# A change to a kernel

A Trainium2 kernel in raw Bass. Each change is traced through the code before it is run; then its result is given, and at the end why.

## The inputs

From the reference program:

~~~python
kernel_name = 'mk_lm_tower_d1_tok_ids1024_r4_1a863f'
~~~

The reference program's inputs, by name, type and shape:

~~~text
x: int32 [4, 512]
L0_tok_v: float32 [512, 1]
L0_tok_Wk: float32 [256, 256]
L0_tok_Wq: float32 [256, 256]
L0_tok_Wv: float32 [256, 256]
L0_attn_qkv_w: float32 [768, 256]
L0_attn_qkv_b: float32 [768]
L0_attn_out_w: float32 [256, 256]
L0_attn_out_b: float32 [256]
L0_ffn_W1: float32 [1024, 256]
L0_ffn_b1: float32 [1024]
L0_ffn_W2: float32 [256, 1024]
L0_ffn_b2: float32 [256]
L0_ffn_scale: float32 []
~~~

## The kernel

This version passes the check below. Parts that the changes do not touch are left out, as marked.

~~~python
from contextlib import ExitStack
from itertools import islice
import numpy as np
import concourse.bass as bass
from concourse import mybir
F32 = mybir.dt.float32
F32R = mybir.dt.float32r
I32 = mybir.dt.int32
ALU = mybir.AluOpType
ACT = mybir.ActivationFunctionType
AX = mybir.AxisListType
P = 128
B, T = 4, 512
D = 256
HID = 1024
HEADS, HD = 16, 16
NT = T // P
ND = D // P
NH = HID // P
GH = 4
NG = HEADS // GH
GR = GH * HD
VW = 32
MAXROW = 96
STK = MAXROW + 2
SLOTS = 3
LEAD = 24
EARLY = 3
WIDE = 44
GELUS = 4
EPS = 1e-5
PROBS = 3
RING = 2
def tower_kernel(nc, A):
    ctx = ExitStack()
    with ctx:
        def sb(name, shape, dt=F32):
            return ctx.enter_context(nc.sbuf_tensor(name, shape, dt))
        def sem(name):
            return ctx.enter_context(nc.semaphore(name))
        one_r = sb("one_r", [P, P], F32R)
        ident = one_r[:, :].bitcast(F32)
        causal = sb("causal", [P, P])
        iota_free = sb("iota_free", [P, D])
        row_id = sb("row_id", [P, ND])
        minus_half = sb("minus_half", [P, NT])
        toep = [sb(f"toep_{c}", [P, T], F32R) for c in "hl"]
        g_mat = [sb(f"g_mat_{c}", [P, ND, D], F32R) for c in "hl"]
        wvT = [sb(f"wvT_{c}", [P, ND, D], F32R) for c in "hl"]
        wqkvT = [sb(f"wqkvT_{c}", [P, ND, 3 * D], F32R) for c in "hl"]
        woT = [sb(f"woT_{c}", [P, ND, D], F32R) for c in "hl"]
        qk_bias = sb("qk_bias", [P, 4])
        v_bias = sb("v_bias", [P, D])
        out_bias = sb("out_bias", [P, D])
        b1_col = sb("b1_col", [P, NH])
        b2_row = sb("b2_row", [P, D])
        scale = sb("scale", [P, 1])
        idx_row = sb("idx_row", [P, T], I32)
        idx_col_i = sb("idx_col_i", [P, (B + 1) * NT], I32)
        idx_col = sb("idx_col", [P, (B + 1) * NT])
        onehot = sb("onehot", [P, NT, D], F32R)
        onehotT = sb("onehotT", [P, ND, T], F32R)
        pool_a = sb("pool_a", [P, 8192], F32R)
        tok = sb("tok", [P, NT, D])
        tok_n = sb("tok_n", [P, NT, D])
        qk = [sb(f"qk_{c}", [P, 4, T], F32R) for c in "hl"]
        h = sb("h", [P, NT, D])
        xn = sb("xn", [P, NT, D])
        xT = [sb(f"xT_{c}", [P, ND, T], F32R) for c in "hl"]
        stats = sb("stats", [P, NT, 6])
        mean_var = sb("mean_var", [P, NT, 2])
        var_eps = sb("var_eps", [P, NT])
        rstd = sb("rstd", [P, NT])
        shift = sb("shift", [P, NT])
        table_switch = sb("table_switch", [P, 1])
        k_stack = sb("k_stack", [P, SLOTS, GH * T], F32R)
        q_stack = sb("q_stack", [P, SLOTS, GH * T], F32R)
        v_ext = sb("v_ext", [P, NT, HEADS, VW])
        probs = sb("probs", [P, PROBS * GH * T])
        row_max = sb("row_max", [P, 2, GH * NT])
        neg_max = [sb(f"neg_max_{c}", [GH * NT, 2, P], F32R) for c in "hl"]
        attT = sb("attT", [P, T])
        inv_sum = sb("inv_sum", [P, NT, GH])
        odd_scaled = sb("odd_scaled", [P, ND, 8])
        hidT = [sb(f"hidT_{c}", [P, RING, T], F32R) for c in "hl"]
        def cut(pool, at, *shape):
            n = int(np.prod(shape))
            names = " ".join(f"d{i}" for i in range(len(shape)))
            sizes = {f"d{i}": s for i, s in enumerate(shape[1:], 1)}
            v = pool[:, at:at + n]
            return v if len(shape) == 1 else v.rearrange(f"p ({names}) -> p {names}", **sizes)
        mixT = xT
        qgT = [hidT[c][:, 0:ND, :] for c in range(2)]
        ev = cut(pool_a, 2560, NT, 2, D)
        tri = [k * T - P * (k * (k - 1) // 2) for k in range(NT)]
        att = [cut(pool_a, 0, 1280), cut(pool_a, 1280, 1280)]
        w1_now = [cut(pool_a, 0, ND, HID), cut(pool_a, 2048, ND, HID)]
        w2_now = [cut(pool_a, 4096, NH, D), cut(pool_a, 6144, NH, D)]
        probs_ring = probs[:, :].rearrange("p (s h n) -> p s h n", s=PROBS, h=GH)
        w1_full = probs[:, 2048:4096].rearrange("p (j n) -> p j n", j=ND)
        w2_full = probs[:, 4096:6144].rearrange("p (k n) -> p k n", k=NH)
        gelu = probs[:, 0:2048].rearrange("p (k n) -> p k n", k=GELUS)
        ident_made = attT[:, 0:P]
        rows = [hidT[c][:, 0, 0:D] for c in range(2)]
        wstage = probs[:, :]
        def pb(name, shape):
            return ctx.enter_context(nc.psum_tensor(name, shape, F32))
        bank = [pb(f"bank{n}", [P, T])[:, :] for n in range(8)]
        QG, EV, MIX = (0, 1, 2, 3), (0, 1, 2, 3), (0, 1)
        ATT_FIRST, TOK_FIRST = (2, 3, 0, 1), (2, 3, 0, 1)
        ATT, TOK = (4, 4, 4, 4), (7, 5, 6, 4)
        TOK_ORDER = (2, 3, 0, 1)
        TURN, QK, V = ((2, 3), (4, 5), (2, 3)), (4, 5, 2, 3), (2, 3)
        ODD, SUM, UP = 4, (0, 1, 6, 7), (2, 3, 4, 5)
        def max_bank(n):
            return (4 if n < LEAD else 3) + n % 3
        def scoresT_bank(n):
            return n % 3 if n < WIDE else (2, 0, 1, 3, 5)[(n - WIDE) % 5]
        idx_in = sem("idx_in")
        cols_in = sem("cols_in")
        small_loaded = sem("small_loaded")
        w_loaded = [sem(f"w_loaded{i}") for i in range(4)]
        consts = sem("consts")
        split_h, split_l = sem("split_h"), sem("split_l")
        g_made, g_split_h = sem("g_made"), sem("g_split_h")
        v_set, stacks_set = sem("v_set"), sem("stacks_set")
        idx_ready = sem("idx_ready")
        S = {n: sem(n) for n in (
            "onehot_made", "qg_sum", "mix_sum", "ev_sum", "qg_made", "mix_h", "mix_l", "ev_made",
            "att_sum", "att_masked", "att_h", "att_l", "tok_sum", "tok_made",
            "tok_eps", "tok_rstd", "tok_normed", "h_eps", "h_rstd", "h_normed", "h_shift", "rest_normed", "turned", "xT_h", "xT_l", "rows_h", "rows_l", "odd_turned", "odd_made",
            "qk_sum", "qk_h", "qk_l", "v_sum", "v_made",
            "scores", "reduced", "max_turned", "max_h", "max_l",
            "scoresT", "exped", "pv_done", "attT_made", "att_turned", "recip", "att_out",
            "bias_added", "proj_sum", "resid", "b2_added", "bcast",
            "w1_made", "w1_h", "w1_l", "w2_made", "w2_h", "w2_l",
            "hid_sum", "gelu_made", "hid_h", "hid_l", "hid_used", "out_made")}
        stack_in = [sem(f"stack_in{g}") for g in range(NG)]
        max_in = [sem(f"max_in{g}") for g in range(NG)]
        w1_in, w2_in = sem("w1_in"), sem("w2_in")
        h_free = sem("h_free")
        def seq_waits(eng, b, ahead=0):
            def wait(name, k):
                eng.wait_ge(S[name], b * COUNT[name] + (ahead * COUNT[name] + k))
            return wait
        COUNT = dict(
            onehot_made=6, qg_sum=4, mix_sum=2, ev_sum=4, qg_made=4, mix_h=2, mix_l=2, ev_made=4,
            att_sum=4, att_masked=4, att_h=4, att_l=4, tok_sum=4, tok_made=4,
            tok_eps=1, tok_rstd=1, tok_normed=4, h_eps=2, h_rstd=2, h_normed=1, h_shift=1, rest_normed=3, turned=6, xT_h=6, xT_l=6, rows_h=1, rows_l=1, odd_turned=1, odd_made=1,
            qk_sum=4, qk_h=4, qk_l=4, v_sum=2, v_made=4,
            scores=64, reduced=64, max_turned=4, max_h=4, max_l=4,
            scoresT=64, exped=64, pv_done=16, attT_made=4, att_turned=4, recip=4, att_out=4,
            bias_added=4, proj_sum=4, resid=4, b2_added=4, bcast=4,
            w1_made=4, w1_h=4, w1_l=4, w2_made=2, w2_h=2, w2_l=2,
            hid_sum=8, gelu_made=8, hid_h=8, hid_l=8, hid_used=8, out_made=4)
        def f32(ap):
            return ap.bitcast(F32)
        SPLITS = [(toep, 0, T, 0), (wvT, T, ND * D, 0), (wqkvT, 1024, ND * 3 * D, 1), (woT, 2560, ND * D, 1)]
        def flat(t):
            v = t[:]
            return v if len(v.shape) == 2 else v.rearrange("p a b -> p (a b)")
# ... lines 162 to 187 left out
            def k_rows(g):
                for slot, part in enumerate((0, 1, 0)):
                    sp.dma_start(f32(k_stack[HD * slot:HD * (slot + 1), g % SLOTS, :]),
                                 f32(qk[part][GR * (g % 2):GR * (g % 2 + 1), 2 + g // 2, :])).then_inc(stack_in[g], 16)
            def q_rows(g):
                for slot, part in enumerate((0, 0, 1)):
                    sp.dma_start(f32(q_stack[HD * slot:HD * (slot + 1), g % SLOTS, :]),
                                 f32(qk[part][GR * (g % 2):GR * (g % 2 + 1), g // 2, :])).then_inc(stack_in[g], 16)
            def first_stacks(wait):
                wait("qk_h", 1)
                wait("qk_l", 1)
                k_rows(0)
                wait("qk_h", 2)
                wait("qk_l", 2)
                q_rows(0)
                k_rows(1)
                q_rows(1)
# ... lines 205 to 207 left out
                def stack_max(g):
                    wait("max_h", g + 1)
                    wait("max_l", g + 1)
                    for part in range(2):
                        sp.dma_start(f32(q_stack[MAXROW + part:MAXROW + part + 1, g % SLOTS, :]),
                                     f32(neg_max[part][:, g % 2, :])).then_inc(max_in[g], 16)
# ... lines 214 to 227 left out
                wait("pv_done", NG * NT - PROBS + 1)
                sp.dma_start(w1_full, A["w1T"]).then_inc(w1_in, 16)
                wait("pv_done", NG * NT - PROBS + 2)
                sp.dma_start(w2_full, A["w2T"]).then_inc(w2_in, 16)
                if more:
                    first_stacks(seq_waits(sp, b, 1))
                for i in range(NT):
                    wait("out_made", i + 1)
                    sp.dma_start(A["out"][b, P * i:P * (i + 1), :], h[:, i, :]).then_inc(h_free, 16)
            with sp.Fori(0, B - 1) as b:
                sequence(b, True)
            sequence(B - 1, False)
            sp.wait_ge(h_free, 64 * B + 1)
        @block.gpsimd
        def _(pool):
            pool.memset(ident_made, 0.0).then_inc(consts, 1)
            pool.memset(causal[:, :], 1.0).then_inc(consts, 1)
            pool.memset(minus_half[:, :], -0.5).then_inc(consts, 1)
            pool.iota(iota_free[:, :], [[1, D]], base=0, channel_multiplier=0,
                      allow_small_or_imprecise_dtypes=True).then_inc(consts, 1)
            pool.iota(row_id[:, :], [[P, ND]], base=0, channel_multiplier=1,
                      allow_small_or_imprecise_dtypes=True).then_inc(consts, 1)
            pool.wait_ge(consts, 5)
            pool.affine_select(out=ident_made, in_=ident_made, compare_op=ALU.not_equal, fill=1.0,
                               base=0, pattern=[[-1, P]], channel_multiplier=1).then_inc(consts, 1)
            pool.affine_select(out=causal[:, :], in_=causal[:, :], compare_op=ALU.is_ge, fill=0.0,
                               base=0, pattern=[[1, P]], channel_multiplier=-1).then_inc(consts, 1)
            pool.wait_ge(consts, 6)
            pool.tensor_scalar(one_r[:, :], ident_made, 1.0, 0.0, ALU.mult, ALU.add).then_inc(consts, 1)
            for n, (dst, at, width, load) in enumerate(SPLITS):
                pool.wait_ge(w_loaded[load], 32)
                pool.tensor_scalar(flat(dst[0]), wstage[:, at:at + width], 1.0, 0.0, ALU.mult, ALU.add)\
                    .then_inc(split_h, 1)
            pool.memset(v_ext[:, :, :, HD:VW], 0.0).then_inc(v_set, 1)
            pool.wait_ge(v_set, 1)
            pool.memset(v_ext[:, :, :, HD:HD + 1], 1.0).then_inc(v_set, 1)
            pool.memset(f32(q_stack[0:MAXROW, :, :]), 0.0).then_inc(stacks_set, 1)
            pool.memset(f32(k_stack[0:STK, :, :]), 1.0).then_inc(stacks_set, 1)
            pool.wait_ge(small_loaded, 16 * 6)
            def inverse_std(wait, norm, part, first, last):
                wait(f"{norm}_eps", part + 1)
                pool.tensor_tensor(rstd[:, first:last], var_eps[:, first:last], minus_half[:, first:last], ALU.pow)\
                    .then_inc(S[f"{norm}_rstd"], 1)
            inverse_std(seq_waits(pool, 0), "tok", 0, 0, NT)
            def sequence(b, more):
                wait = seq_waits(pool, b)
                pool.wait_ge(h_free, b * 64 + 1)
                for i in range(NT):
                    wait("tok_made", i + 1)
                    pool.tensor_tensor(h[:, i, :], tok[:, i, :], out_bias[:, :], ALU.add)\
                        .then_inc(S["bias_added"], 1)
                inverse_std(wait, "h", 0, 0, 1)
                inverse_std(wait, "h", 1, 1, NT)
                for i in range(4):
                    wait("w1_h", i + 1)
                    cols = slice(D * i, D * (i + 1))
                    pool.tensor_tensor(w1_now[1][:, :, cols], w1_full[:, :, cols], f32(w1_now[0][:, :, cols]),
                                       ALU.subtract).then_inc(S["w1_l"], 1)
                if more:
                    inverse_std(seq_waits(pool, b, 1), "tok", 0, 0, NT)
                wait("h_normed", 1)
                wait("rest_normed", NT - 1)
                for i in range(NT):
                    pool.tensor_tensor(h[:, i, :], h[:, i, :], b2_row[:, :], ALU.add)\
                        .then_inc(S["b2_added"], 1)
            with pool.Fori(0, B - 1) as b:
                sequence(b, True)
            sequence(B - 1, False)
        @block.scalar
        def _(act):
            for j in range(ND):
                act.wait_ge(g_made, j + 1)
                act.activation(g_mat[0][:, j, :], bank[j][:, 0:D], ACT.Copy).then_inc(g_split_h, 1)
            def tok_operands(wait):
                for j in range(ND):
                    for part in range(2):
                        wait("qg_sum", 2 * j + part + 1)
                        act.activation(qgT[part][:, j, :], bank[QG[2 * j + part]], ACT.Copy).then_inc(S["qg_made"], 1)
                for i in range(NT):
                    wait("ev_sum", i + 1)
                    act.activation(ev[:, i, :, :], bank[EV[i]], ACT.Copy).then_inc(S["ev_made"], 1)
            def mix_high(wait, j):
                wait("mix_sum", j + 1)
                act.activation(mixT[0][:, j, :], bank[MIX[j]], ACT.Copy).then_inc(S["mix_h"], 1)
            def tok_out(wait, n, i, banks):
                wait("tok_sum", n + 1)
                act.activation(tok[:, i, :], bank[banks[i]][:, 0:D], ACT.Copy, bias=0.001)\
                    .then_inc(S["tok_made"], 1)
            def turned_high(wait, n, j):
                wait("turned", ND * n + j + 1)
                act.activation(xT[0][:, j, :], bank[TURN[n][j]], ACT.Copy).then_inc(S["xT_h"], 1)
            def qk_high(wait, n):
                f = (2, 0, 3, 1)[n]
                wait("qk_sum", n + 1)
                act.activation(qk[0][:, f, :], bank[QK[n]], ACT.Identity, bias=qk_bias[:, f:f + 1])\
                    .then_inc(S["qk_h"], 1)
            first = seq_waits(act, 0)
            tok_operands(first)
            for j in range(ND):
                mix_high(first, j)
            for i in range(NT):
                tok_out(first, i, i, TOK_FIRST)
            for j in range(ND):
                turned_high(first, 0, j)
            act.wait_ge(small_loaded, 16 * 6)
            for n in range(4):
                qk_high(first, n)
            def sequence(b, more):
                wait, wait_next = seq_waits(act, b), seq_waits(act, b, 1)
                def max_high(g):
                    wait("max_turned", g + 1)
                    act.activation(neg_max[0][:, g % 2, :], bank[7][0:GH * NT, 0:P], ACT.Copy, scale=-1.0)\
                        .then_inc(S["max_h"], 1)
                if more:
                    tok_operands(wait_next)
                max_high(0)
                if more:
                    for j in range(ND):
                        mix_high(wait_next, j)
                for s in range(NG * NT):
                    g, kb = s // NT, s % NT
                    for i in range(GH):
                        n = GH * s + i
                        wait("scoresT", n + 1)
                        if s >= PROBS and i == 0:
                            wait("pv_done", s - PROBS + 1)
                        act.activation(probs_ring[:, s % PROBS, i, :], bank[scoresT_bank(n)], ACT.Exp,
                                       scale=float(HD) ** -0.5).then_inc(S["exped"], 1)
                        if i == 1 and kb == 2 and g + 1 < NG:
                            max_high(g + 1)
                        if i == 1 and kb == 1 and g >= 1:
                            wait("pv_done", NT * g)
                            act.activation(attT[:, :], bank[6], ACT.Copy).then_inc(S["attT_made"], 1)
                turned_high(wait, 1, 0)
                wait("pv_done", NT * NG)
                act.activation(attT[:, :], bank[6], ACT.Copy).then_inc(S["attT_made"], 1)
                act.activation(table_switch[:, 0:1], minus_half[:, 0:1], ACT.Gelu)
                turned_high(wait, 1, 1)
                if more:
                    wait("bias_added", NT)
                    for n, i in enumerate(TOK_ORDER):
                        tok_out(wait_next, n, i, TOK)
                wait("h_normed", 1)
                act.activation(rows[0], xn[:, 0, :], ACT.Copy).then_inc(S["rows_h"], 1)
                wait("h_rstd", 2)
                wait("h_shift", 1)
                for i in range(1, NT):
                    act.activation(xn[:, i, :], h[:, i, :], ACT.Identity, scale=rstd[:, i:i + 1],
                                   bias=shift[:, i:i + 1]).then_inc(S["rest_normed"], 1)
                for j in range(ND):
                    turned_high(wait, 2, j)
                def w1_high(i):
                    wait("w1_made", i + 1)
                    cols = slice(D * i, D * (i + 1))
                    act.activation(w1_now[0][:, :, cols], w1_full[:, :, cols], ACT.Copy).then_inc(S["w1_h"], 1)
                w1_high(0)
                w1_high(1)
                def w2_high(j):
                    wait("w2_made", j + 1)
                    act.activation(w2_now[0][:, j::ND, :], w2_full[:, j::ND, :], ACT.Copy).then_inc(S["w2_h"], 1)
                def hidden_high(k):
                    if k >= RING:
                        wait("hid_used", k - RING + 1)
                    act.wait_ge(S["gelu_made"], b * NH + k + 1)
                    act.activation(hidT[0][:, k % RING, :], gelu[:, k % GELUS, :], ACT.Copy).then_inc(S["hid_h"], 1)
                for k in range(NH):
                    wait("hid_sum", k + 1)
                    if k >= GELUS:
                        wait("hid_l", k - GELUS + 1)
                    act.activation(gelu[:, k % GELUS, :], bank[UP[k % 4]], ACT.Gelu, bias=b1_col[:, k:k + 1])\
                        .then_inc(S["gelu_made"], 1)
                    if more and k == NH - 1:
                        for j in range(ND):
                            turned_high(wait_next, 0, j)
                    if k:
                        hidden_high(k - 1)
                    if k < ND:
                        w2_high(k)
                        w1_high(2 + k)
                hidden_high(NH - 1)
                if more:
                    for n in range(4):
                        qk_high(wait_next, n)
                        if n == 1:
                            act.activation(table_switch[:, 0:1], minus_half[:, 0:1], ACT.Exp)
            with act.Fori(0, B - 1) as b:
                sequence(b, True)
            sequence(B - 1, False)
        @block.vector
        def _(dve):
            def one_hot(step, seq):
                if step < ND:
                    dve.tensor_scalar(onehotT[:, step, :], idx_row[:, :],
                                      row_id[:, step:step + 1], None, ALU.is_equal).then_inc(S["onehot_made"], 1)
                else:
                    i = step - ND
                    dve.tensor_scalar(onehot[:, i, :], iota_free[:, :], idx_col[:, bass.ds(seq * NT + i, 1)], None,
                                      ALU.is_equal).then_inc(S["onehot_made"], 1)
            dve.wait_ge(cols_in, 16)
            dve.tensor_copy(idx_col[:, :], idx_col_i[:, :]).then_inc(idx_ready, 1)
            dve.wait_ge(idx_in, 16)
            dve.wait_ge(consts, 8)
            dve.wait_ge(idx_ready, 1)
            for step in range(6):
                one_hot(step, 0)
            def weight_low(n):
                dst, at, width, _ = SPLITS[n]
                dve.wait_ge(split_h, n + 1)
                dve.tensor_tensor(flat(dst[1]), wstage[:, at:at + width], f32(flat(dst[0])), ALU.subtract)\
                    .then_inc(split_l, 1)
            for j in range(ND):
                dve.wait_ge(g_split_h, j + 1)
                dve.tensor_tensor(g_mat[1][:, j, :], bank[j][:, 0:D], f32(g_mat[0][:, j, :]), ALU.subtract)\
                    .then_inc(split_l, 1)
            for n in (0, 1):
                weight_low(n)
            def mix_low(wait, j):
                wait("mix_h", j + 1)
                dve.tensor_tensor(mixT[1][:, j, :], bank[MIX[j]], f32(mixT[0][:, j, :]), ALU.subtract)\
                    .then_inc(S["mix_l"], 1)
            def att_split(wait, k, banks):
                wait("att_sum", k + 1)
                diag = bank[banks[k]][:, P * k:P * (k + 1)]
                dve.tensor_tensor(diag, diag, causal[:, :], ALU.mult).then_inc(S["att_masked"], 1)
                cols = slice(tri[k], tri[k] + T - P * k)
                wait("att_masked", k + 1)
                dve.tensor_copy(att[0][:, cols], bank[banks[k]][:, P * k:T]).then_inc(S["att_h"], 1)
                wait("att_h", k + 1)
                dve.tensor_tensor(att[1][:, cols], bank[banks[k]][:, P * k:T], f32(att[0][:, cols]),
                                  ALU.subtract).then_inc(S["att_l"], 1)
            def row_stats(wait, src, made, i):
                wait(made, i + 1)
                dve.bn_stats(stats[:, i, :], src[:, i, :])
            def variance(norm, first, last):
                dve.drain()
                for i in range(first, last):
                    dve.bn_aggr(mean_var[:, i, :], stats[:, i, :])
                dve.drain()
                dve.tensor_scalar(var_eps[:, first:last], mean_var[:, first:last, 1], EPS, None, ALU.add)\
                    .then_inc(S[f"{norm}_eps"], 1)
            def apply_norm(wait, dst, src, norm, part, first, last):
                wait(f"{norm}_rstd", part + 1)
                for i in range(first, last):
                    dve.tensor_scalar(dst[:, i, :], src[:, i, :], mean_var[:, i, 0:1], rstd[:, i:i + 1],
                                      ALU.subtract, ALU.mult).then_inc(S[f"{norm}_normed"], 1)
            def turned_low(wait, n, j):
                wait("xT_h", ND * n + j + 1)
                dve.tensor_tensor(xT[1][:, j, :], bank[TURN[n][j]], f32(xT[0][:, j, :]),
                                  ALU.subtract).then_inc(S["xT_l"], 1)
            def qk_low(wait, n):
                f = (2, 0, 3, 1)[n]
                wait("qk_h", n + 1)
                dve.scalar_tensor_tensor(out=qk[1][:, f, :], in0=bank[QK[n]],
                                         scalar=qk_bias[:, f:f + 1], in1=f32(qk[0][:, f, :]),
                                         op0=ALU.add, op1=ALU.subtract).then_inc(S["qk_l"], 1)
            def values(wait, i):
                wait("v_sum", i // 2 + 1)
                dve.tensor_tensor(
                    v_ext[:, i, :, 0:HD],
                    bank[V[i // 2]][:, D * (i % 2):D * (i % 2 + 1)].rearrange("p (h d) -> p h d", d=HD),
                    v_bias[:, :].rearrange("p (h d) -> p h d", d=HD), ALU.add).then_inc(S["v_made"], 1)
            def max_of(wait, n):
                g = n // (GH * NT)
                at = n % (GH * NT)
                wait("scores", n + 1)
                dve.reduce_max(row_max[:, g % 2, at:at + 1], bank[max_bank(n)], axis=AX.X)\
                    .then_inc(S["reduced"], 1)
# ... lines 495 to 520 left out
            def sequence(b, more):
                wait, wait_next = seq_waits(dve, b), seq_waits(dve, b, 1)
                def max_low(g):
                    wait("max_h", g + 1)
                    dve.scalar_tensor_tensor(out=neg_max[1][:, g % 2, :], in0=bank[7][0:GH * NT, 0:P], scalar=-1.0,
                                             in1=f32(neg_max[0][:, g % 2, :]), op0=ALU.mult, op1=ALU.subtract)\
                        .then_inc(S["max_l"], 1)
                def normalise(g):
                    wait("att_turned", g + 1)
                    o = bank[7].rearrange("p (n h w) -> p n h w", n=NT, h=GH)
                    dve.reciprocal(inv_sum[:, :, :], o[:, :, :, HD]).then_inc(S["recip"], 1)
                    wait("recip", g + 1)
                    dve.tensor_tensor(
                        xn[:, :, GR * g:GR * (g + 1)].rearrange("p n (h d) -> p n h d", h=GH), o[:, :, :, 0:HD],
                        inv_sum[:, :, :].unsqueeze(3).broadcast_to([P, NT, GH, HD]), ALU.mult)\
                        .then_inc(S["att_out"], 1)
                MG = GH * NT
                for n in range(EARLY, MG + 5):
                    max_of(wait, n)
                    if n == MG + 1:
                        max_low(0)
                    if more and n >= MG + 3:
                        mix_low(wait_next, n - MG - 3)
                for n in range(MG + 5, NG * MG):
                    max_of(wait, n)
                    if n % MG == 2 and n > 2 * MG:
                        max_low(n // MG - 1)
                    if n == 3 * MG - 1:
# ... lines 549 to 579 left out
                def w1_fold(i):
                    wait("bcast", i // 2 + 1)
                    for j in range(ND):
                        last = dve.scalar_tensor_tensor(
                            out=w1_full[:, j, D * i:D * (i + 1)], in0=bank[6 + i // 2][:, D * (i % 2):D * (i % 2 + 1)],
                            scalar=odd_scaled[:, j, i:i + 1], in1=w1_full[:, j, D * i:D * (i + 1)],
                            op0=ALU.mult, op1=ALU.add)
                    last.then_inc(S["w1_made"], 1)
                def w2_fold(j):
                    for i in range(4):
                        wait("bcast", 2 + i // 2 + 1)
                        last = dve.scalar_tensor_tensor(
                            out=w2_full[:, j::ND, 64 * i:64 * (i + 1)],
                            in0=bank[i // 2][:, D * (i % 2):D * (i % 2 + 1)].rearrange("p (q r) -> p r q", r=4),
                            scalar=odd_scaled[:, j, 4 + i:5 + i], in1=w2_full[:, j::ND, 64 * i:64 * (i + 1)],
                            op0=ALU.mult, op1=ALU.add)
                    last.then_inc(S["w2_made"], 1)
                def w2_low(j):
                    wait("w2_h", j + 1)
                    dve.tensor_tensor(w2_now[1][:, j::ND, :], w2_full[:, j::ND, :], f32(w2_now[0][:, j::ND, :]),
                                      ALU.subtract).then_inc(S["w2_l"], 1)
# ... lines 601 to 612 left out
                for k in range(NH):
                    if k == 1:
                        w2_low(1)
                    if more and k == 3:
                        wait_next("tok_made", NT)
                        for i in range(NT):
                            dve.bn_stats(stats[:, i, :], tok[:, i, :])
                        variance("tok", 0, NT)
                    if more and k == 4:
                        apply_norm(wait_next, tok_n, tok, "tok", 0, 0, NT)
                    if more and k >= 5:
                        one_hot(2 * (k - 5), b + 2)
                        one_hot(2 * (k - 5) + 1, b + 2)
                    if more and k == NH - 2:
                        for j in range(ND):
                            turned_low(wait_next, 0, j)
# ... lines 629 to 652 left out
        def _(pe):
            def split_product(out, lhs, rhs, inner):
                passes = [(k, a, c) for k in range(inner) for a, c in ((0, 0), (0, 1), (1, 0))]
                for n, (k, a, c) in enumerate(passes):
                    last = pe.matmul(out, lhs(a, k), rhs(c, k), start=(n == 0), stop=(n == len(passes) - 1))
                return last
# ... lines 659 to 666 left out
            def qg_product(j, part):
                for k in range(ND):
                    last = pe.matmul(bank[QG[2 * j + part]], g_mat[part][:, k, P * j:P * (j + 1)],
                                     onehotT[:, k, :], start=(k == 0), stop=(k == ND - 1))
                last.then_inc(S["qg_sum"], 1)
            def mix_product(wait, j):
                wait("ev_made", j + 1)
                for part in range(2):
                    for k in range(NT):
                        last = pe.matmul(bank[MIX[j]][:, P * k:T], onehot[:, k, P * j:P * (j + 1)],
                                         toep[part][:, 0:T - P * k], start=(part == 0 and k == 0),
                                         stop=(part == 1 and k == NT - 1))
                last.then_inc(S["mix_sum"], 1)
            def ev_product(wait, i):
                wait("qg_made", i + 1)
                for part in range(2):
                    for k in range(ND):
                        last = pe.matmul(bank[EV[i]][:, D * part:D * (part + 1)],
                                         onehotT[:, k, P * i:P * (i + 1)], wvT[part][:, k, :],
                                         start=(k == 0), stop=(k == ND - 1))
                last.then_inc(S["ev_sum"], 1)
            def att_product(wait, k, banks):
                wait("mix_l", ND)
                split_product(bank[banks[k]][:, P * k:T], lambda a, j: mixT[a][:, j, P * k:P * (k + 1)],
                              lambda c, j: qgT[c][:, j, P * k:T], ND).then_inc(S["att_sum"], 1)
            def tok_product(wait, i, banks):
                wait("att_l", i + 1)
                split_product(bank[banks[i]][:, 0:D],
                              lambda a, k: att[a][:, tri[k] + P * (i - k):tri[k] + P * (i - k + 1)],
                              lambda c, k: ev[:, k, c, :], i + 1).then_inc(S["tok_sum"], 1)
# ... lines 697 to 702 left out
                    qg_product(j, part)
            for i in range(NT):
                ev_product(first, i)
            for j in range(ND):
                mix_product(first, j)
            first("ev_made", NT)
            for k in range(NT):
                att_product(first, k, ATT_FIRST)
            for i in range(NT):
                tok_product(first, i, TOK_FIRST)
            def turn(n, src, j, wait_block=None):
                for i in range(NT):
                    if wait_block:
                        wait_block(i)
                    last = pe.transpose(bank[TURN[n][j]][:, P * i:P * (i + 1)],
                                        src[:, i, P * j:P * (j + 1)], ident[:, :])
                last.then_inc(S["turned"], 1)
            def value_products():
                for i in range(NT):
                    last = split_product(bank[V[i // 2]][:, D * (i % 2):D * (i % 2 + 1)],
                                         lambda a, k: xT[a][:, k, P * i:P * (i + 1)],
                                         lambda c, k: wqkvT[c][:, k, 2 * D:3 * D], ND)
                    if i % 2:
                        last.then_inc(S["v_sum"], 1)
            def qk_product(wait, n):
                f = (2, 0, 3, 1)[n]
                if n >= 2:
                    wait("v_made", 2 * n - 2)
                split_product(bank[QK[n]], lambda a, k: wqkvT[a][:, k, P * f:P * (f + 1)],
                              lambda c, k: xT[c][:, k, :], ND).then_inc(S["qk_sum"], 1)
            def scores_for_max(b, ahead, n):
                g, hd, i = n // (GH * NT), n // NT % GH, n % NT
                if n >= 3:
                    seq_waits(pe, b, ahead)("reduced", n - 2)
                if n % (GH * NT) == 0:
                    pe.wait_ge(stack_in[g], b * 96 + (ahead * 96 + 96))
                at = T * hd
                pe.matmul(bank[max_bank(n)], q_stack[0:80, g % SLOTS, at + P * i:at + P * (i + 1)],
                          k_stack[0:80, g % SLOTS, at:at + T], start=True, stop=True).then_inc(S["scores"], 1)
            first("tok_normed", NT)
            for j in range(ND):
                turn(0, tok_n, j)
            pe.wait_ge(split_l, ND + 3)
            pe.wait_ge(v_set, 2)
            first("xT_h", ND)
            first("xT_l", ND)
            for n in (0, 1):
                qk_product(first, n)
            value_products()
            for n in range(EARLY):
                if n < 2:
                    qk_product(first, 2 + n)
                scores_for_max(0, 0, n)
            pe.wait_ge(split_l, ND + len(SPLITS))
            def sequence(b, more):
                wait, wait_next = seq_waits(pe, b), seq_waits(pe, b, 1)
                def turn_max(g):
                    wait("reduced", GH * NT * (g + 1))
                    if g == 1:
                        wait("max_l", 1)
                    elif g >= 2:
                        wait("att_out", g - 1)
                    pe.transpose(bank[7][0:GH * NT, 0:P], row_max[:, g % 2, :], ident[:, :])\
                        .then_inc(S["max_turned"], 1)
                def scoresT_block(s, i):
                    g, kb, n = s // NT, s % NT, GH * s + i
                    if kb == 0 and i == 0:
                        pe.wait_ge(max_in[g], b * 32 + 32)
                    if n >= 3:
                        wait("exped", n - 2 if n < WIDE + 3 else n - 4)
                    if n == WIDE:
                        wait("reduced", NG * MG)
                    pe.matmul(bank[scoresT_bank(n)], k_stack[0:STK, g % SLOTS, T * i + P * kb:T * i + P * (kb + 1)],
                              q_stack[0:STK, g % SLOTS, T * i:T * (i + 1)], start=True, stop=True)\
                        .then_inc(S["scoresT"], 1)
                def weigh_values(s):
                    g, kb = s // NT, s % NT
                    if s == 0:
                        wait("reduced", LEAD)
                    wait("exped", GH * (s + 1))
                    if kb == 0 and g >= 1:
                        wait("attT_made", g)
                    for i in range(GH):
                        last = pe.matmul(bank[6][VW * i:VW * (i + 1), :], v_ext[:, kb, GH * g + i, :],
                                         probs_ring[:, s % PROBS, i, :], start=(kb == 0), stop=(kb == NT - 1))
                    last.then_inc(S["pv_done"], 1)
                def turn_out(g):
                    wait("attT_made", g + 1)
                    if g + 1 < NG:
                        wait("max_l", g + 2)
                    else:
                        wait("att_out", g)
                    for i in range(NT):
                        last = pe.transpose(bank[7][:, P * i:P * (i + 1)], attT[:, P * i:P * (i + 1)], ident[:, :])
                    last.then_inc(S["att_turned"], 1)
                MG = GH * NT
                left = iter(range(EARLY, NG * MG))
                def more_scores(count):
                    for n in islice(left, count):
                        scores_for_max(b, 0, n)
                if more:
                    wait_next("onehot_made", 6)
                    for j in range(ND):
                        for part in range(2):
                            if j:
                                wait("qk_l", 3 + part)
                            qg_product(j, part)
                            more_scores(1)
                    for i in range(NT):
                        ev_product(wait_next, i)
                        more_scores(2)
                    more_scores(MG + 1 - 15)
                    turn_max(0)
                    more_scores(2)
                    for j in range(ND):
                        mix_product(wait_next, j)
                        more_scores(1)
                    more_scores(LEAD - MG - 5)
                    wait_next("mix_l", ND)
                    wait_next("ev_made", NT)
                else:
                    wait("qk_l", 4)
                    more_scores(MG + 1 - EARLY)
                    turn_max(0)
                    more_scores(LEAD - MG - 1)
                for s in range(NG * NT):
                    g, kb = s // NT, s % NT
                    for i in range(GH):
                        scoresT_block(s, i)
                        more_scores(1)
                        if s >= 12 and i == 2:
                            weigh_values(s - 1)
                        if i == 1 and kb == 2 and g + 1 < NG:
                            turn_max(g + 1)
                        if more and i == 1 and s >= 10 and s - 10 < NT:
                            if s == 10:
                                wait("reduced", NG * MG)
                            else:
                                wait_next("att_l", s - 10)
                            att_product(wait_next, s - 10, ATT)
                    if kb == 1 and g >= 1:
                        turn_out(g - 1)
                    if 0 < s < 12:
                        weigh_values(s - 1)
                    if s == 14:
                        wait("att_out", 2)
                        if more:
                            wait_next("att_l", NT)
                        turn(1, xn, 0)
                weigh_values(NG * NT - 1)
                def project(k, i):
                    for n, (a, c) in enumerate(((0, 0), (0, 1), (1, 0))):
                        last = pe.matmul(bank[i][:, 0:D], xT[a][:, k, P * i:P * (i + 1)], woT[c][:, k, :],
                                         start=(k == 0 and n == 0), stop=(k == ND - 1 and n == 2))
                    return last
                wait("xT_h", ND + 1)
                wait("xT_l", ND + 1)
                for i in range(NT):
                    project(0, i)
                turn_out(NG - 1)
                if more:
                    tok_product(wait_next, 2, TOK)
                wait("att_out", NG)
                turn(1, xn, 1)
                if more:
                    tok_product(wait_next, 3, TOK)
                wait("xT_h", 2 * ND)
                wait("xT_l", 2 * ND)
                for i in range(NT):
                    project(1, i).then_inc(S["proj_sum"], 1)
                if more:
                    for i in (0, 1):
                        tok_product(wait_next, i, TOK)
                    wait_next("tok_made", NT)
                wait("h_normed", 1)
                for j in range(ND):
                    last = pe.transpose(bank[ODD][:, P * j:P * (j + 1)], xn[:, 0, P * j:P * (j + 1)], ident[:, :])
                last.then_inc(S["odd_turned"], 1)
                def broadcast(n):
                    for i in range(2):
                        token = 2 * (2 * n + i) + 1
                        for part in range(2):
                            last = pe.matmul(bank[(6, 7, 0, 1)[n]][:, D * i:D * (i + 1)],
                                             one_r[:, token:token + 1].broadcast_to([P, P]), rows[part],
                                             start=(part == 0), stop=(part == 1))
                    last.then_inc(S["bcast"], 1)
                wait("rows_h", 1)
                wait("rows_l", 1)
                broadcast(0)
                turn(2, xn, 0, lambda i: i and wait("rest_normed", i))
                turn(2, xn, 1)
                broadcast(1)
                broadcast(2)
                broadcast(3)
                wait("xT_h", 3 * ND)
                wait("xT_l", 3 * ND)
                def up(k):
                    if k % 2 == 0:
                        wait("w1_h", k // 2 + 1)
                        wait("w1_l", k // 2 + 1)
                    if k >= 4:
                        wait("gelu_made", k - 3)
                    split_product(bank[UP[k % 4]], lambda a, j: w1_now[a][:, j, P * k:P * (k + 1)],
                                  lambda c, j: xT[c][:, j, :], ND).then_inc(S["hid_sum"], 1)
                AHEAD = 4
                for k in range(AHEAD):
                    up(k)
                for k in range(NH):
                    if k < ND:
                        wait("w2_h", k + 1)
                        wait("w2_l", k + 1)
                    if k == 0:
                        wait("w1_made", 4)
                        wait("w2_made", ND)
                    wait("hid_h", k + 1)
                    wait("hid_l", k + 1)
                    for i in range(NT):
                        for n, (a, c) in enumerate(((0, 0), (0, 1), (1, 0))):
                            last = pe.matmul(bank[SUM[i]][:, 0:D],
                                             hidT[a][:, k % RING, P * i:P * (i + 1)], w2_now[c][:, k, :],
                                             start=(k == 0 and n == 0), stop=(k == NH - 1 and n == 2))
                    last.then_inc(S["hid_used"], 1)
                    if k + AHEAD < NH:
                        up(k + AHEAD)
                    if more and k == 3:
                        wait_next("tok_normed", NT)
                        wait("gelu_made", 6)
                        for j in range(ND):
                            turn(0, tok_n, j)
                    if more and k == 5:
                        wait("gelu_made", NH)
                        wait_next("xT_h", ND)
                        wait_next("xT_l", ND)
                        for n in (0, 1):
                            qk_product(wait_next, n)
                    if more and k == 6:
                        value_products()
                if more:
                    for n in range(EARLY):
                        if n < 2:
                            qk_product(wait_next, 2 + n)
                        if n == 2:
                            wait("out_made", NT)
                        scores_for_max(b, 1, n)
            with pe.Fori(0, B - 1) as b:
                sequence(b, True)
            sequence(B - 1, False)
def _layouts(x, tok_v, tok_Wk, tok_Wq, tok_Wv, qkv_w, qkv_b, out_w, out_b, W1, b1, W2, b2, scale):
    idx = np.concatenate([np.asarray(x), np.asarray(x)[:1]])
    qkv_w, qkv_b = np.asarray(qkv_w), np.asarray(qkv_b)
    order = [part * D + (g * GH + hd) * HD + d
             for part in range(2) for g in range(NG) for d in range(HD) for hd in range(GH)]
    rows = np.concatenate([qkv_w[order], qkv_w[2 * D:]])
    return {
        "idx": idx,
        "idx_cols": idx.reshape(B + 1, NT, P)[:, :, ::-1].transpose(2, 0, 1).reshape(P, (B + 1) * NT),
        "v_pad": np.concatenate([np.zeros(P - 1, np.float32), np.asarray(tok_v)[:, 0]]),
        "wq": np.asarray(tok_Wq), "wk": np.asarray(tok_Wk), "wvT": np.asarray(tok_Wv).T,
        "wqkvT": rows.T,
        "qk_bias": qkv_b[order].reshape(4, P).T, "v_bias": qkv_b[2 * D:],
        "woT": np.asarray(out_w).T, "out_bias": np.asarray(out_b),
        "w1T": np.asarray(W1).T.reshape(ND, P, HID).transpose(1, 0, 2), "b1_col": np.asarray(b1).reshape(NH, P).T,
        "w2T": np.asarray(W2).T.reshape(NH, P, D).transpose(1, 0, 2), "b2": np.asarray(b2), "scale": np.asarray(scale).reshape(1),
    }
def kernel(**inputs):
    import concourse.bacc as _bacc
    from concourse.bass_utils import run_bass_kernel_spmd as _run
    names = ["x", "L0_tok_v", "L0_tok_Wk", "L0_tok_Wq", "L0_tok_Wv", "L0_attn_qkv_w", "L0_attn_qkv_b",
             "L0_attn_out_w", "L0_attn_out_b", "L0_ffn_W1", "L0_ffn_b1", "L0_ffn_W2", "L0_ffn_b2", "L0_ffn_scale"]
    laid = _layouts(*(inputs[n] for n in names))
    nc = _bacc.Bacc("TRN2", target_bir_lowering=False, num_devices=1)
    arrays, A = {}, {}
    for name, a in laid.items():
        a = np.ascontiguousarray(a)
        arrays[f"in_{name}_dram"] = a
        A[name] = nc.dram_tensor(f"in_{name}_dram", a.shape, mybir.dt.from_np(a.dtype), kind="ExternalInput").ap()
    A["out"] = nc.dram_tensor("out_dram", (B, T, D), F32, kind="ExternalOutput").ap()
# ... lines 980 to 983 left out
~~~

## The check

Each version is built for the chip and then run in the instruction-level simulator with its race detector on. The run must end, and the outputs must be finite and agree with the reference within bounds. A version can fail by a data race, a semaphore race, a deadlock, NaN or inf, wrong values, a read of memory that it has not written, or a refusal by the build. The simulator fills memory that was never written with NaN and refuses most reads of bytes that still belong to an earlier tile.

## Change 1, to the kernel above

~~~diff
--- before.py
+++ after.py
@@ -24,7 +24,7 @@
 MAXROW = 96
 STK = MAXROW + 2
 SLOTS = 3
-LEAD = 24
+LEAD = 23
 EARLY = 3
 WIDE = 44
 GELUS = 4
~~~

### Trace

1. The diff has one hunk: `LEAD = 24` becomes 23. It alters three places. They are `max_bank(n)` (PSUM banks 3 to 6, used by the matmuls of `scores_for_max` and the reads in `max_of`), the counts `more_scores(LEAD - MG - 5)` and `more_scores(LEAD - MG - 1)`, and `wait("reduced", LEAD)` in `weigh_values(0)`. No shape or buffer size changes.

2. Counts on the PE queue when `more` is true, with MG = 16. `left` starts at 3. The four qg steps take 3..6 and the four ev steps take 7..14. `more_scores(2)` takes 15, 16, then `turn_max(0)`, then 17, 18; the mix steps take 19, 20. `LEAD - MG - 5` is now 2, giving 21, 22 (it was 21..23). When `more` is false, 3..16 are followed by six, 17..22. In both paths n = 23 is now issued after `scoresT_block(0, 0)`.

3. Does the one-step shift starve a later wait? Slot k (scoresT n = k) now issues score 23 + k, and score 63 falls in slot 40. `turn_max(1)` in slot 9 needs 32 reduced and scores through 32 are issued. `turn_max(2)` in slot 25 needs 48 and 48 is issued. `turn_max(3)` in slot 41 needs 64, all issued. At s = 10, i = 1 (slot 41), `wait("reduced", NG * MG)` is also feasible. `max_low(1)` follows `max_of(34)` in slot 11, before `max_in[1]` is needed in slot 16; `max_low(2)` follows score 50 in slot 27, before slot 32. No cycle appears in the printed lines.

4. Does `weigh_values(0)` still protect bank 6? It waits for 23 reductions. Under the new rule only n < 23 with n % 3 == 2 uses bank 6, the last being n = 20. The wait covers it, so bank 6 is closed.

5. Bank rotation across the switch from `(4 if n < LEAD else 3) + n % 3`:
   - n = 20: 4 + 2 = 6
   - n = 21: 4 + 0 = 4
   - n = 22: 4 + 1 = 5
   - n = 23: 3 + 2 = 5 (with LEAD = 24 it was 6)
   - n = 24: 3 + 0 = 3
   - n = 25: 3 + 1 = 4
   - n = 26: 3 + 2 = 5

   Scores 22 and 23 are adjacent and share bank 5.

6. Is the write of score 23 ordered behind the read of score 22? The guard is `if n >= 3: seq_waits(pe, b, ahead)("reduced", n - 2)`. At n = 23 it asks for 21 reductions, which are scores 0..20. Reusing bank 5 safely needs reduction 22 finished, a count of 23. The guard is two short.

7. Could another PE wait before score 23 supply that order? `wait_next("mix_l", ND)` is met by `mix_low` at DVE n = 19 and 20, so it orders reads through 20. `scoresT_block(0, 0)` waits on `max_in[0]`, whose DMAs wait for `max_h` and `max_l` count 1; `max_low(0)` follows `max_of(17)`. `wait_next("ev_made", NT)` concerns ScalarE. `wait("reduced", LEAD)` sits in `weigh_values(0)`, reached during s = 1, after score 23. None orders `max_of(22)` first. Some sp and sequence lines are left out, and no order is taken from them.

8. Does score 22 itself hold the pair apart? `max_of(22)` waits for scores count 23, so it starts after matmul 22 completes. PE can then run scoresT 0 into bank 0 and score 23 into bank 5 while VectorE does `reduce_max` over bank 5. Both cover 128 partitions and 512 columns. The Trainium skill's PSUM page says a TensorE write and a VectorE read on the same bank and quadrant must be semaphore-guarded; the hardware does not arbitrate and raises a collision. Time taken by the `max_in` DMA may separate them on some schedule, but no semaphore does.

9. Other pairs at the switch: n = 24 enters bank 3, whose ev contents are released by `ev_made`, or by the earlier waits when `more` is false. n = 25 in bank 4 follows 21 and waits for 23 reductions, which covers it. n = 26 in bank 5 waits for 24, covering 23. Only the 22/23 pair is open.

10. Weighing: the unordered write and read recur in every sequence, `more` or not. Overwritten maxima would be a later symptom, and they might barely show because a softmax maximum only shifts. The counts still let every wait be met. The forecast is a data race on PSUM bank 5, between matmul 23 on PE and `reduce_max` 22 on VectorE.

Verdict before the run: it fails with a data race (chance of passing: 4 in 100).

### Result

The version failed with a data race.

~~~text
PsumBankConflict: PSUM bank conflict (core 0): PE WRITE(bank5) and the earlier DVE READ(bank5) both use PSUM bank 5, partitions 0-31, and nothing orders them: the earlier instruction is DVE instruction #82 and engine PE is only synchronized with DVE instructions through #80.
Prior Instruction I-1351 : DVE TensorReduce wait:S[scores]>=R[DVE_tmp_1348] out=[dt.float32@row_max_set+22:[[32, 128], [1, 1]]] in=[dt.float32@bank5_set:[[512, 128], [1, 512]]] op=AluOpType.max axis=AxisListType.X  update:S[reduced]++1
Current Instruction I-2443 :  PE Matmult wait:S[reduced]>=R[PE_tmp_2440] out=[dt.float32@bank5_set:[[512, 128], [1, 512]]] in=[dt.float32r@k_stack_set+2560:[[6144, 80], [1, 512]], dt.float32r@q_stack_set+2944:[[6144, 80], [1, 128]]] start_tensor_calc=True stop_tensor_calc=True tile_size=(128, 128) tile_position=(0, 0)  update:S[scores]++1
~~~

## Trying a fix

Step 6 found this fault: I-2443 is matmul 23, whose guard counts 21 reductions, and I-1351 is the `reduce_max` of score 22 (`row_max_set+22`) on bank 5. DVE #80 against #82 is the two-count gap. Matmul 23 needs 23 reductions, so its guard must count `n` at `n == LEAD`.

~~~diff
--- before.py
+++ after.py
@@ -734,5 +734,5 @@
                 g, hd, i = n // (GH * NT), n // NT % GH, n % NT
                 if n >= 3:
-                    seq_waits(pe, b, ahead)("reduced", n - 2)
+                    seq_waits(pe, b, ahead)("reduced", n if n == LEAD else n - 2)
                 if n % (GH * NT) == 0:
                     pe.wait_ge(stack_in[g], b * 96 + (ahead * 96 + 96))
~~~

Score 23 now waits for 23 reductions, which include `max_of(22)`. Matmul 22 is already issued, and `max_low(0)` and both `mix_low` calls depend only on earlier PE work, so the longer wait closes no cycle. Scores 24 to 26 keep sufficient counts, and bank 6 stays covered by `wait("reduced", LEAD)`. The remaining risk is a left-out line that relies on the old issue position of scores, which the shift by one slot could expose. Chance of passing: 92 in 100.

The patched version passed the check.

The pass confirms that a count of 23 at `n == LEAD` orders the pair and closes no cycle; the patched version was not run on a chip. It cures the fault with `LEAD = 23` kept, and gives up issuing score 23 while reductions 21 and 22 are open. One correction: "only on earlier PE work" omits ScalarE's `max_h` and `mix_h`.

## Why change 1 failed

The deciding rule, on the Trainium skill's PSUM page, is that accesses of two engines to one bank and quadrant must be ordered. The page says that the hardware neither arbitrates nor stalls and that colliding reads mostly get wrong data, so a chip would be exposed too (not run). Before the change the switch fell on 24, a multiple of three: each bank was reused at least three scores later, which `n - 2` covers.

The trace in hindsight. The forecast was right. Step 5 decided it by listing the banks across the switch, and step 6 by counting the guard; both hold. Step 7 excluded the other printed PE waits while noting that some lines are left out, and the message bears that out for the pair. The result settles the doubt of step 8 over the `max_in` DMA delay: the checker judges order, not time. It does not settle whether overwritten maxima would show in the output. Step 3's finding of no deadlock was untested by the failing run; the patched version, which keeps the shifted issue positions, ran to its end.

To carry over. When a constant moves the switch point of a bank-rotation formula, list the banks for the indices on both sides of it and compare each reuse distance with the count that the guard waits for. Here the old switch at 24 fell on a multiple of three and kept the distance, while 23 cut it to one.
